# A change to a kernel

A Trainium2 kernel in raw Bass. Each change is traced through the code before it is run; then its result is given, and at the end why.

## The inputs

From the reference program:

~~~python
kernel_name = 'mk_sandwich_d1_jaxref_r8_60c4e7'
~~~

The reference program's inputs, by name, type and shape:

~~~text
L0_attn_x: float32 [2, 1024, 128]
L0_attn_Wq: float32 [128, 1024]
L0_attn_Wk: float32 [128, 1024]
L0_attn_Wv: float32 [128, 1024]
L0_attn_Wo: float32 [1024, 128]
L0_attn_bo: float32 [128]
L0_attn_rel_pos_bias: float32 [16, 128]
L0_ffn_Wfc_s: float32 [128, 512]
L0_ffn_bfc_s: float32 [512]
L0_ffn_Wproj_s: float32 [512, 128]
L0_ffn_bproj_s: float32 [128]
L0_ffn_Wr: float32 [128, 8]
L0_ffn_Wfc: float32 [8, 128, 512]
L0_ffn_bfc: float32 [8, 512]
L0_ffn_Wproj: float32 [8, 512, 128]
L0_ffn_bproj: float32 [8, 128]
~~~

## The kernel

This version passes the check below. Parts that the changes do not touch are left out, as marked.

~~~python
from contextlib import ExitStack
import concourse.bass as bass
from concourse import mybir
def transformer_block(
    nc: bass.Bass,
    x: bass.AP,
    Wqk: bass.AP,
    Wv: bass.AP,
    Wo2: bass.AP,
    bo: bass.AP,
    rel_steps: bass.AP,
    layer_bias: bass.AP,
    Wfc_s: bass.AP,
    Wproj_s: bass.AP,
    Wr: bass.AP,
    W_halves: bass.AP,
    W_bias: bass.AP,
    out: bass.AP,
):
    f32 = mybir.dt.float32
    f32r = mybir.dt.float32r
    i32 = mybir.dt.int32
    u32 = mybir.dt.uint32
    ALU = mybir.AluOpType
    ACT = mybir.ActivationFunctionType
    AX = mybir.AxisListType.X
    P = 128
    B, T, D = x.shape
    H = rel_steps.shape[1]
    HD = Wv.shape[1]
    DH = HD // H
    NB = B * T // P
    QB = T // P
    HI_BY_ACT = 3
    S = B * QB
    CH = 4
    W = CH * P
    NC = QB // CH
    E = Wr.shape[1]
    NE = E + 1
    HID = Wfc_s.shape[1]
    HB = HID // P
    NCH = NB // CH
    HALVES = 2 * E
    TS = 2 * P
    NJ = TS // P
    NT = (2 * B * T + E * (TS - 1)) // TS
    ROW = D + 2
    HI_OF_TILE = 2
    NW = 6
    NO = 4
    RE = B * T
    EA, EB = 7, 2
    ROWS = H * P * (EA + EB)
    assert ROWS >= (E - 1) * RE + (NT - RE // TS) * TS
    EPS = 1e-5
    MASKED = 1e30
    SCALE = -1.0 / DH
    NORMS = ([(0, CH * c) for c in range(NCH)] + [(n, QB * b) for b in range(B) for n in (1, 2)]
             + [(3, CH * c) for c in range(NCH)])
    norms_to = lambda n, lo: NORMS.index((n, lo)) + 1
    assert (P, D, DH, B, NC) == (128, 128, 64, 2, 2)
    LAG_PE = 2
    LAG_ACT = 2
    LAG_DVE = 2
    GROUPS = [1 if i < CH else 2 for i in range(QB)]
    G_UNIT = sum(GROUPS)
    G_HEAD = B * G_UNIT
    def group_of(s, g):
        return (s // QB) * G_UNIT + sum(GROUPS[: s % QB]) + g
    PV_SLOT = {}
    WO_SLOT = {}
    PV0 = [7, 8, 9, 9]
    PV1 = [11, 11, 11, 12, 13, 13, 14, 14]
    WO = [11, 15]
    QK = [0, 1]
    for _b in range(B):
        for _c, _pv in enumerate((PV0, PV1)):
            for _s in sorted(set(_pv)):
                PV_SLOT[QB * _b + _s] = (_b, _c, _pv.index(_s), len(_pv) - _pv[::-1].index(_s))
            WO_SLOT[QB * _b + WO[_c]] = (_b, _c)
    QK_SLOT = {QK[0]: (0, 1, 0), QK[1]: (0, 1, 1), QB + QK[0]: (1, 0, 0), QB + QK[1]: (1, 0, 1)}
    TAIL = max(WO_SLOT) + 1
    SHARED_USE = sorted([(s, "qk", n, b, half) for s, (n, b, half) in QK_SLOT.items()]
                        + [(s % S, "wo", -(s // S), b, c) for s, (b, c) in WO_SLOT.items()])
    assert len({u[0] for u in SHARED_USE}) == len(SHARED_USE)
    v_dram = nc.dram_tensor("v_scratch", (B * T, HD), f32, kind="Internal").ap()
    split_dram = nc.dram_tensor("split_scratch", (HALVES, P, 2 * HID), f32, kind="Internal").ap()
    rows_dram = nc.dram_tensor("rows_scratch", (ROWS, ROW), f32, kind="Internal").ap()
    y_dram = nc.dram_tensor("y_scratch", (2 * B * T + ROWS, D), f32, kind="Internal").ap()
    ctx = ExitStack()
    with ctx:
        def sb(name, shape, dt=f32):
            return ctx.enter_context(nc.sbuf_tensor(name, shape, dt))
        def pb(name, shape):
            return ctx.enter_context(nc.psum_tensor(name, shape, f32))
        def sem(name):
            return ctx.enter_context(nc.semaphore(name))
        x_sb = sb("x_sb", [P, NB, D])
        normed_rows = sb("normed_rows", [P, NB, ROW])
        normed = normed_rows[:, :, 0:D]
        acc = sb("acc", [P, NB, D])
        nT_hi = sb("nT_hi", [P, B * T], f32r)
        nT_lo = sb("nT_lo", [P, B * T], f32r)
        wqk = sb("wqk", [P, H, 2 * DH])
        wqk_hl = sb("wqk_hl", [P, 4 * DH], f32r)
        wqk_hi, wqk_lo = wqk_hl[:, 0:2 * DH], wqk_hl[:, 2 * DH:4 * DH]
        wv = sb("wv", [P, HD])
        wo = sb("wo", [P, H, D])
        far = sb("far", [P, H])
        bias_all = sb("bias_all", [P, H, 2 * P])
        bias_b = [sb(f"bias_{b}", [P, T]) for b in range(B)]
        q_hl = [sb(f"q_hl{b}", [P, T], f32r) for b in range(B)]
        k_hl = [sb(f"k_hl{b}", [P, 2, T], f32r) for b in range(B)]
        v_raw = [sb(f"v_raw{b}", [P, QB, DH]) for b in range(B)]
        v_hl = [sb(f"v_hl{b}", [P, QB, 2 * DH], f32r) for b in range(B)]
        probs = [sb(f"probs{r}", [P, T]) for r in range(4)]
        pT_hi = [sb(f"pT_hi{c}", [P, CH * (c + 1), W], f32r) for c in range(NC)]
        pT_lo = [sb(f"pT_lo{c}", [P, CH * (c + 1), W], f32r) for c in range(NC)]
        oT = [sb(f"oT{c}", [P, W]) for c in range(NC)]
        head_out = [sb(f"head_out{c}", [P, W]) for c in range(NC)]
        row_min = sb("row_min", [P, S])
        row_sum = sb("row_sum", [P, S])
        row_inv = sb("row_inv", [P, S])
        ident = sb("ident", [P, P])
        bo_all = sb("bo_all", [P, D])
        stats = sb("stats", [P, NB, 6])
        mv = sb("mv", [P, NB, 2])
        var_eps = sb("var_eps", [P, NB])
        warm = sb("warm", [P, 1])
        minus_half = sb("minus_half", [P, NB])
        newton = sb("newton", [P, NB])
        rstd = sb("rstd", [P, NB])
        wv_hi = pT_hi[1][:, 0:2, :].rearrange("p a b -> p (a b)")
        wv_lo = pT_lo[1][:, 0:2, :].rearrange("p a b -> p (a b)")
        wfc_raw = v_raw[0][:].rearrange("p a b -> p (a b)")
        wfc_hi, wfc_lo = pT_hi[0][:, 0, :], pT_hi[0][:, 1, :]
        wproj_raw = bias_b[0][:, 0:HB * D].rearrange("p (k d) -> p k d", d=D)
        wproj_hi = pT_hi[0][:, 2, :].rearrange("p (k d) -> p k d", d=D)
        wproj_lo = pT_hi[0][:, 3, :].rearrange("p (k d) -> p k d", d=D)
        flat = lambda a: a.rearrange("p a b -> p (a b)")
        acc_rows = lambda a, c: flat(a[:])[:, c * W:(c + 1) * W]
        half_raw = flat(normed_rows[:])[:, 0:HID]
        half_hl = flat(normed_rows[:])[:, HID:3 * HID].bitcast(f32r)
        rows = [normed_rows[:], flat(bias_all[:])[:, 0:NB * ROW].rearrange("p (t r) -> p t r", r=ROW)]
        halves = lambda a: [a[:, 0:2 * HID], a[:, 2 * HID:4 * HID]]
        tile_w = [halves(flat(k_hl[0][:])), halves(flat(k_hl[1][:])), [q_hl[0][:], q_hl[1][:]],
# ... lines 148 to 194 left out
        logit = sb("logit", [P, NB, E])
        rank = sb("rank", [P, NB, E])
        pick = [sb(f"pick{i}", [P, NB, E]) for i in range(2)]
        order = sb("order", [P, E])
        top = [sb(f"top{i}", [P, NB]) for i in range(2)]
        first = sb("first", [P, NB])
        acc_T = acc[:].rearrange("p t d -> p (t d)")
        offset = sb("offset", [P, NB])
        shift = sb("shift", [P, NB])
        score_ps = pb("score_ps", [P, 2 * T])
        trans_ps = [pb(f"trans_ps{r}", [P, W]) for r in range(2)]
        out_ps = pb("out_ps", [P, W])
        shared_ps = pb("shared_ps", [P, W])
        banks = [score_ps[:, r * W:(r + 1) * W] for r in range(4)]
        turned = [out_ps, shared_ps]
        def scores_at(i):
            return P if i == CH else 0
        def scores_of(i):
            return score_ps[:, i * W:(i + 1) * W] if i < CH else score_ps[:, (i % 2) * T + scores_at(i):(i % 2 + 1) * T]
        def scores_before(i):
            banks_of = lambda j: {j} if j < CH else {2 * (j % 2), 2 * (j % 2) + 1}
            return max(j for j in range(i - QB, i) if banks_of(j % QB) & banks_of(i)) + 1
        act_passed = sem("act_passed")
        dve_passed = sem("dve_passed")
        pool_passed = sem("pool_passed")
        x_loaded = [sem(f"x_loaded{c}") for c in range(NCH)]
        wqk_loaded = sem("wqk_loaded")
        wv_loaded = sem("wv_loaded")
        wo_loaded = sem("wo_loaded")
        bo_loaded = sem("bo_loaded")
        acc_started = sem("acc_started")
        small_loaded = sem("small_loaded")
        bias_loaded = [sem(f"bias_loaded{i}") for i in range(2)]
        var_ready = sem("var_ready")
        root_ready = sem("root_ready")
        ident_ready = sem("ident_ready")
        pool_done = sem("pool_done")
        dve_done = sem("dve_done")
        wqk_scaled = sem("wqk_scaled")
        wv_hi_done = sem("wv_hi_done")
        wv_split = sem("wv_split")
        normed_ready = sem("normed_ready")
        moe_in_ready = sem("moe_in_ready")
        offset_ready = sem("offset_ready")
        out_normed = sem("out_normed")
        nT_psum = sem("nT_psum")
        nT_hi_ready = sem("nT_hi_ready")
        nT_ready = sem("nT_ready")
        v_psum = sem("v_psum")
        v_evac_act = sem("v_evac_act")
        v_evac_dve = sem("v_evac_dve")
        v_stored = [sem(f"v_stored{r}") for r in range(4)]
        late_stored = sem("late_stored")
        zeros_ready = sem("zeros_ready")
        wqk_hi_done = sem("wqk_hi_done")
        wqk_ready = sem("wqk_ready")
        bias_ready = sem("bias_ready")
        v_loaded = [sem(f"v_loaded{b}") for b in range(B)]
        v_hi_done = sem("v_hi_done")
        v_ready = sem("v_ready")
        qk_psum = sem("qk_psum")
        qk_hi = sem("qk_hi")
        qk_lo = sem("qk_lo")
        q_copied = [sem(f"q_copied{b}") for b in range(B)]
        acc_added = sem("acc_added")
        k_copied = [sem(f"k_copied{b}") for b in range(B)]
        scores_ready = sem("scores_ready")
        far_zeroed = sem("far_zeroed")
        min_ready = sem("min_ready")
        probs_ready = sem("probs_ready")
        pT_psum = sem("pT_psum")
        pT_hi_ready = sem("pT_hi_ready")
        pT_ready = sem("pT_ready")
        inv_ready = sem("inv_ready")
        oT_psum = sem("oT_psum")
        far_used = sem("far_used")
        oT_ready = sem("oT_ready")
        wo_psum = sem("wo_psum")
        wo_scaled = sem("wo_scaled")
        moe_w_loaded = sem("moe_w_loaded")
        half_loaded = sem("half_loaded")
        half_hi_done = sem("half_hi_done")
        half_ready = sem("half_ready")
        half_stored = sem("half_stored")
        rows_emptied = sem("rows_emptied")
        empty_moved = sem("empty_moved")
        tables_ready = sem("tables_ready")
        picks_ready = sem("picks_ready")
        rank_psum = sem("rank_psum")
        before_ready = sem("before_ready")
        table_ready = sem("table_ready")
        fields_ready = sem("fields_ready")
        slots_ready = sem("slots_ready")
        rows_named = sem("rows_named")
        rows_copied = sem("rows_copied")
        dispatched = sem("dispatched")
        shared_turned = sem("shared_turned")
        shared_ready = sem("shared_ready")
        tile_w_loaded = [sem(f"tile_w_loaded{i}") for i in range(NW)]
        tile_bias_loaded = [sem(f"tile_bias_loaded{i}") for i in range(NW)]
        tile_rows_loaded = [sem(f"tile_rows_loaded{i}") for i in range(NW)]
        xT_psum = sem("xT_psum")
        xT_hi_ready = sem("xT_hi_ready")
        xT_ready = sem("xT_ready")
        tile_fc_psum = sem("tile_fc_psum")
        tile_hidden = sem("tile_hidden")
        tile_hi_act = sem("tile_hi_act")
        tile_hi_dve = sem("tile_hi_dve")
        tile_lo = sem("tile_lo")
        tile_psum = sem("tile_psum")
        yT_ready = sem("yT_ready")
        y_psum = sem("y_psum")
        y_ready = sem("y_ready")
        y_stored = [sem(f"y_stored{i}") for i in range(NO)]
        y_loaded = [sem(f"y_loaded{c}") for c in range(NCH)]
        y_summed = sem("y_summed")
        wfc_hi_done = sem("wfc_hi_done")
        wfc_ready = sem("wfc_ready")
        wr_ready = sem("wr_ready")
        logit_psum = sem("logit_psum")
        exp_ready = sem("exp_ready")
        logit_ready = sem("logit_ready")
        fc_psum = sem("fc_psum")
        wproj_hi_done = sem("wproj_hi_done")
        wproj_ready = sem("wproj_ready")
        hidden_ready = sem("hidden_ready")
        hidden_hi_act = sem("hidden_hi_act")
        hidden_hi_dve = sem("hidden_hi_dve")
        hidden_lo_ready = sem("hidden_lo_ready")
        moe_psum = sem("moe_psum")
        gated_ready = sem("gated_ready")
        result_ready = sem("result_ready")
        result_stored = sem("result_stored")
        block = ctx.enter_context(nc.Block())
        x_blocks = x.rearrange("b (t p) d -> p (b t) d", p=P)
        out_blocks = out.rearrange("b (t p) d -> p (b t) d", p=P)
        @block.sync
        def _(sp):
            def load_x(c):
                sp.dma_start(x_sb[:, CH * c:CH * (c + 1), :],
                             x_blocks[:, CH * c:CH * (c + 1), :]).then_inc(x_loaded[c], 16)
            load_x(0)
            load_x(1)
            sp.dma_start(wqk[:], Wqk).then_inc(wqk_loaded, 16)
            load_x(2)
            load_x(3)
            sp.dma_start(bias_all[:, 0:1, :], rel_steps[:, 0:1, :]).then_inc(bias_loaded[0], 16)
            sp.dma_start(bias_all[:, 1:H, :], rel_steps[:, 1:H, :]).then_inc(bias_loaded[1], 16)
            sp.dma_start(wo[:], Wo2).then_inc(wo_loaded, 16)
            sp.dma_start(wr[:], Wr).then_inc(small_loaded, 16)
            sp.dma_start(layer_bias_T[:], layer_bias).then_inc(small_loaded, 16)
            def store_v(t):
                sp.wait_ge(v_evac_act, t + 1)
                sp.wait_ge(v_evac_dve, t + 1)
                if t in v_late:
                    for half in range(2):
                        sp.dma_start(v_dram[t * P:(t + 1) * P, half * W:(half + 1) * W], v_half(t, half)).then_inc(late_stored, 16)
                else:
                    sp.dma_start(v_dram[t * P:(t + 1) * P, :], probs[t % 4][:]).then_inc(v_stored[t % 4], 16)
            def load_v(h, b):
                src = bass.AP(v_dram.tensor, h * DH + b * T * HD, [[HD, P], [P * HD, QB], [1, DH]])
                sp.dma_start(v_raw[b][:], src).then_inc(v_loaded[b], 16)
            def place_q(h, b):
                sp.wait_ge(qk_lo, h * (2 * B) + 2 * b + 2)
                for part in range(2):
                    sp.dma_start(q_hl[b][part * DH:(part + 1) * DH, :].bitcast(f32),
                                 k_hl[b][0:DH, part, :].bitcast(f32)).then_inc(q_copied[b], 16)
            def place_k(h, b):
                sp.wait_ge(q_copied[b], h * 32 + 32)
                sp.dma_start(k_hl[b][0:DH, :, :].bitcast(f32), k_hl[b][DH:P, :, :].bitcast(f32))\
                  .then_inc(k_copied[b], 16)
            def load_half(h):
                sp.dma_start(half_raw, bass.AP(W_halves.tensor, h * (P * HID), [[HID, P], [1, HID]])).then_inc(half_loaded, 16)
            def store_half(h):
                sp.wait_ge(half_ready, h + 1)
                sp.dma_start(bass.AP(split_dram.tensor, h * (P * 2 * HID), [[2 * HID, P], [1, 2 * HID]]),
                             half_hl.bitcast(f32)).then_inc(half_stored, 16)
            def store_empty(h):
                sp.wait_ge(empty_moved, h + 1)
                for rows_of, lo, n in ((empty_a, 0, EA), (empty_b, H * P * EA, EB)):
                    sp.dma_start(bass.AP(rows_dram.tensor, lo * ROW + h * (P * n * ROW), [[n * ROW, P], [1, n * ROW]]),
                                 rows_of.rearrange("p j r -> p (j r)")).then_inc(rows_emptied, 16)
            def head(h, last=False):
                if not (isinstance(h, int) and h == 0):
                    sp.wait_ge(v_ready, h * B)
                load_v(h, 1)
                place_q(h, 1)
                place_k(h, 1)
                if not last:
                    sp.wait_ge(v_ready, h * B + 1)
                    load_v(h + 1, 0)
                    place_q(h + 1, 0)
                    place_k(h + 1, 0)
                store_half(h)
                store_empty(h)
                if not last:
                    load_half(h + 1)
            for t in range(NB):
                store_v(t)
                if t == 5:
                    place_q(0, 0)
                if t == 7:
                    place_k(0, 0)
                if t == late - 1:
                    for r in range(4):
                        sp.wait_ge(v_stored[r], 16 * (QB // 4))
                    load_v(0, 0)
            for r in range(4):
                sp.wait_ge(v_stored[r], 16 * (late // 4))
            sp.wait_ge(late_stored, 16 * 2 * len(v_late))
            sp.wait_ge(nT_ready, NCH)
            load_half(0)
            head(0)
            with sp.Fori(1, H - 1) as h:
                head(h)
            head(H - 1, last=True)
            sp.wait_ge(v_ready, (H - 1) * B + 1)
            sp.wait_ge(min_ready, (H - 1) * S + QB)
            sp.dma_start(wfc_raw, Wfc_s).then_inc(moe_w_loaded, 16)
            sp.dma_start(wproj_raw, Wproj_s.rearrange("(k p) n -> p k n", p=P)).then_inc(moe_w_loaded, 16)
            def load_weights(i):
                e = sp.value_load(tile_expert_i[0:1, i:i + 1], min_val=0, max_val=E - 1)
                if i >= NW:
                    sp.wait_ge(yT_ready, i - NW + 1)
                elif i == NW - 2:
                    sp.wait_ge(fc_psum, NCH * HB)
                for part in range(2):
                    sp.dma_start(tile_w[i % NW][part].bitcast(f32),
                                 bass.AP(split_dram.tensor, e * (2 * P * 2 * HID) + part * (P * 2 * HID),
                                         [[2 * HID, P], [1, 2 * HID]])).then_inc(tile_w_loaded[i % NW], 16)
                sp.dma_start(tile_bias[:, i, :], bass.AP(W_bias.tensor, e * (P * 8), [[8, P], [1, 8]]))\
                  .then_inc(tile_bias_loaded[i % NW], 16)
            def load_rows(i):
                first_row = sp.value_load(tile_base_i[0:1, i:i + 1], min_val=0, max_val=ROWS - TS)
                if i >= NW:
                    sp.wait_ge(xT_psum, i - NW + 1)
                sp.dma_start(tile_rows[i], bass.AP(rows_dram.tensor, first_row * ROW, [[ROW, P], [P * ROW, NJ], [1, ROW]]))\
                  .then_inc(tile_rows_loaded[i % NW], 16)
            sp.wait_ge(half_stored, 16 * HALVES)
            sp.wait_ge(scores_ready, H * S)
            sp.wait_ge(oT_psum, H * B * NC)
            sp.wait_ge(table_ready, 1)
            for i in range(NW - 2):
                load_weights(i)
            sp.wait_ge(dispatched, 16 * 2 * NB)
            for i in range(NW - 2):
                load_rows(i)
            for i in range(NW - 2, NT):
                load_weights(i)
                load_rows(i)
            for i in range(NT - NO, NT):
                sp.wait_ge(y_stored[i % NO], 16 * NJ * (i // NO + 1))
            for c in range(NCH):
                for k in range(2):
                    lo = k * B * T + c * W
                    sp.dma_start(y_part[k][:, CH * c:CH * (c + 1), :],
                                 y_dram[lo:lo + W, :].rearrange("(t p) d -> p t d", p=P)).then_inc(y_loaded[c], 16)
            for c in range(NCH):
                sp.wait_ge(result_ready, c + 1)
                sp.dma_start(out_blocks[:, CH * c:CH * (c + 1), :],
                             normed[:, CH * c:CH * (c + 1), :]).then_inc(result_stored, 16)
            sp.wait_ge(result_stored, 16 * NCH)
        @block.gpsimd
        def _(pool):
            own = [0]
            def then_wait(ins):
                own[0] += 1
                ins.then_inc(pool_done, 1)
                pool.wait_ge(pool_done, own[0])
            then_wait(pool.memset(ident[:], 0.0))
            pool.affine_select(out=ident[:], in_=ident[:], compare_op=ALU.not_equal, fill=1.0, base=0,
                               pattern=[[-1, P]], channel_multiplier=1).then_inc(ident_ready, 1)
            def make_tables():
                then_wait(pool.iota(token[:], pattern=[[P, NB]], base=0, channel_multiplier=1))
                then_wait(pool.iota(count_i[:], pattern=[[1, NT]], base=0, channel_multiplier=0))
                then_wait(pool.tensor_copy(count[:], count_i[:]))
                then_wait(pool.tensor_scalar(ones[:], ident[:], 0.0, 1.0, ALU.mult, ALU.add))
                then_wait(pool.tensor_scalar(taken[:, NB * E:(NB + 1) * E], ident[:, 0:E], 0.0, None, ALU.mult))
                then_wait(pool.tensor_copy(before_me[:], ones[:]))
                then_wait(pool.affine_select(out=before_me[:], in_=before_me[:], compare_op=ALU.is_gt, fill=0.0, base=0,
                                             pattern=[[1, P]], channel_multiplier=-1))
                pool.sem_inc(tables_ready, 1)
            def make_empty():
                pool.wait_ge(wv_split, 1)
                for rows_of, lo, n in ((empty_a, 0, EA), (empty_b, H * P * EA, EB)):
                    then_wait(pool.memset(rows_of, 0.0))
                    then_wait(pool.iota(empty_dest[:, 0:n], pattern=[[1, n]], base=2 * B * T + lo, channel_multiplier=n))
                    then_wait(pool.tensor_copy(rows_of[:, :, D + 1].bitcast(i32), empty_dest[:, 0:n]))
            def move_empty(h):
                if isinstance(h, int) and h == 0:
                    pool.sem_inc(empty_moved, 1)
                    return
                pool.wait_ge(rows_emptied, h * 32)
                pool.sem_inc(pool_passed, 1)
                for rows_of, n in ((empty_a, EA), (empty_b, EB)):
                    dest = rows_of[:, :, D + 1].bitcast(i32)
                    last = pool.tensor_scalar(dest, dest, P * n, None, ALU.add)
                last.then_inc(empty_moved, 1)
            def split_half(h):
                pool.wait_ge(half_loaded, h * 16 + 16)
                if not (isinstance(h, int) and h == 0):
                    pool.sem_inc(pool_passed, 1)
                    pool.wait_ge(half_stored, h * 16)
                pool.sem_inc(pool_passed, 1)
                pool.tensor_copy(half_hl[:, 0:HID], half_raw).then_inc(half_hi_done, 1)
                pool.wait_ge(half_hi_done, h + 1)
                pool.sem_inc(pool_passed, 1)
                pool.tensor_tensor(half_hl[:, HID:2 * HID], half_raw, half_hl[:, 0:HID], ALU.subtract).then_inc(half_ready, 1)
            def root(n, lo, hi):
                pool.wait_ge(var_ready, norms_to(n, lo))
                pool.tensor_tensor(rstd[:, lo:hi], var_eps[:, lo:hi], minus_half[:, lo:hi], ALU.pow).then_inc(root_ready, 1)
            def split_wqk(h):
                pool.sem_inc(pool_passed, 1)
                pool.tensor_copy(wqk_hi, wqk[:, h, :]).then_inc(wqk_hi_done, 1)
                pool.wait_ge(wqk_hi_done, h + 1)
                pool.sem_inc(pool_passed, 1)
                pool.tensor_tensor(wqk_lo, wqk[:, h, :], wqk_hi, ALU.subtract).then_inc(wqk_ready, 1)
            def shape_bias(h):
                then_wait(pool.tensor_scalar(bias_all[:, h, :], bias_all[:, h, :], far[:, h:h + 1], SCALE,
                                             ALU.subtract, ALU.mult))
                near = bias_all[:, h, P:2 * P]
                then_wait(pool.affine_select(out=near, in_=near, compare_op=ALU.is_ge, fill=MASKED, base=0,
                                             pattern=[[-1, P]], channel_multiplier=1))
            def take_bias(h, b):
                pool.sem_inc(pool_passed, 1)
                pool.tensor_copy(bias_b[b][:, T - 2 * P:T], bias_all[:, h, :]).then_inc(bias_ready, 1)
            def zero_pads():
                for c in range(NC):
                    for part in (pT_hi, pT_lo):
                        zero = part[c][:, CH * c + CH - 1, (CH - 2) * P:(CH - 1) * P]
                        pool.tensor_scalar(zero, ident[:], 0.0, None, ALU.mult).then_inc(zeros_ready, 1)
            def split_v(h, b):
                n = h * B + b
                pool.wait_ge(v_loaded[b], h * 16 + 16)
                pool.sem_inc(pool_passed, 1)
                pool.tensor_copy(v_hl[b][:, :, 0:DH], v_raw[b][:]).then_inc(v_hi_done, 1)
                pool.wait_ge(v_hi_done, n + 1)
                pool.tensor_tensor(v_hl[b][:, :, DH:2 * DH], v_raw[b][:], v_hl[b][:, :, 0:DH],
                                   ALU.subtract).then_inc(v_ready, 1)
            def add_head(h, b, c):
                n = h * (B * NC) + b * NC + c
                pool.wait_ge(wo_scaled, n + 1)
                if isinstance(n, int) and n == 0:
                    pool.wait_ge(acc_started, B)
                else:
                    pool.wait_ge(acc_added, n)
                blocks = slice(QB * b + CH * c, QB * b + CH * (c + 1))
                pool.tensor_tensor(acc[:, blocks, :], acc[:, blocks, :],
                                   head_out[c][:].rearrange("p (t d) -> p t d", d=D), ALU.add)\
                    .then_inc(acc_added, 1)
            def slot(h, s, carried, last):
                if carried and s + S in WO_SLOT:
                    add_head(h - 1, *WO_SLOT[s + S])
                if s in WO_SLOT:
                    add_head(h, *WO_SLOT[s])
                if s == 1:
                    if carried:
                        pool.wait_ge(min_ready, h * S)
                    take_bias(h, 1)
                if s == 5:
                    pool.wait_ge(qk_psum, h * (2 * B) + 2 * B)
                    if not last:
                        split_wqk(h + 1)
                    if carried:
                        pool.wait_ge(oT_psum, h * (B * NC))
                    split_v(h, 1)
                if s == 0 and not carried:
                    pool.wait_ge(bias_loaded[1], 16)
                    then_wait(pool.tensor_copy(far[:, 1:H], bias_all[:, 1:H, 0]))
                elif not carried:
                    shape_bias(s)
                if s in (QB, QB + 1) and not carried:
                    b = s - QB
                    pool.wait_ge(bo_loaded, 16)
                    pool.wait_ge(late_stored, 16 * 2 * len(v_late))
                    pool.tensor_copy(acc[:, QB * b:QB * (b + 1), :],
                                     bo_all[:].unsqueeze(1).broadcast_to([P, QB, D])).then_inc(acc_started, 1)
                if s == QB and not last:
                    pool.wait_ge(min_ready, h * S + QB)
                    take_bias(h + 1, 0)
                if s == QB + 2:
                    split_half(h)
                if s == QB + 3:
                    move_empty(h)
                if s == QB + 5 and not last:
                    pool.wait_ge(oT_psum, h * (B * NC) + NC)
                    split_v(h + 1, 0)
            then_wait(pool.memset(minus_half[:], -0.5))
            root(0, 0, CH)
            root(0, CH, 2 * CH)
            pool.memset(bias_b[0][:, 0:T - 2 * P], 0.0).then_inc(far_zeroed, 1)
            root(0, 2 * CH, 3 * CH)
            root(0, 3 * CH, 4 * CH)
            pool.wait_ge(wqk_loaded, 16)
            pool.wait_ge(wqk_scaled, 1)
            split_wqk(0)
            pool.memset(bias_b[1][:, 0:T - 2 * P], 0.0).then_inc(far_zeroed, 1)
            zero_pads()
            make_tables()
            pool.wait_ge(nT_ready, NCH)
            make_empty()
            pool.wait_ge(bias_loaded[0], 16)
            then_wait(pool.tensor_copy(far[:, 0:1], bias_all[:, 0:1, 0]))
            shape_bias(0)
            take_bias(0, 0)
            split_v(0, 0)
            for s in range(S):
                slot(0, s, False, False)
            with pool.Fori(1, H - 1) as h:
                for s in range(S):
                    slot(h, s, True, False)
            for s in range(S):
                slot(H - 1, s, True, True)
            def split_wfc():
                pool.wait_ge(moe_w_loaded, 32)
                pool.tensor_copy(wfc_hi, wfc_raw).then_inc(wfc_hi_done, 1)
                pool.wait_ge(wfc_hi_done, 1)
                pool.tensor_tensor(wfc_lo, wfc_raw, wfc_hi, ALU.subtract).then_inc(wfc_ready, 1)
            def split_wproj():
                pool.tensor_copy(wproj_hi, wproj_raw).then_inc(wproj_hi_done, 1)
                pool.wait_ge(wproj_hi_done, 1)
                pool.tensor_tensor(wproj_lo, wproj_raw, wproj_hi, ALU.subtract).then_inc(wproj_ready, 1)
            def name_rows():
                pool.wait_ge(half_stored, 16 * HALVES)
                pool.wait_ge(rows_emptied, 32 * H)
                for i in range(2):
                    pool.tensor_scalar(rows[i][:, :, D + 1].bitcast(i32), token[:], i * B * T, None, ALU.add).then_inc(rows_named, 1)
            def dispatch(b):
                pool.wait_ge(slots_ready, b + 1)
                pool.wait_ge(fields_ready, b + 1)
                pool.wait_ge(rows_named, 2)
                pool.wait_ge(moe_in_ready, QB * (b + 1))
                for i in range(2):
                    if i:
                        pool.wait_ge(rows_copied, b + 1)
                    for t in range(QB * b, QB * (b + 1)):
                        pool.indirect_dma_start(rows_dram, bass.IndirectOffsetOnAxis(slot_u[i][:, t:t + 1], 0),
                                                rows[i][:, t, :], None).then_inc(dispatched, 16)
            def store_tile(i):
                pool.wait_ge(y_ready, i + 1)
                for j in range(NJ):
                    pool.indirect_dma_start(y_dram, bass.IndirectOffsetOnAxis(tile_rows[i][:, j, D + 1:D + 2].bitcast(u32), 0),
                                            tile_out[i % NO][:, j, :], None).then_inc(y_stored[i % NO], 16)
            name_rows()
            pool.wait_ge(small_loaded, 16 * 2)
            then_wait(pool.tensor_copy(wr_hi, wr[:]))
            pool.tensor_tensor(wr_lo, wr[:], wr_hi, ALU.subtract).then_inc(wr_ready, 1)
            root(1, 0, QB)
            for s in range(S, TAIL):
                if s in WO_SLOT:
                    if WO_SLOT[s] == (B - 1, NC - 1):
                        pool.wait_ge(oT_psum, H * B * NC - 1)
                    add_head(H - 1, *WO_SLOT[s])
            root(2, 0, QB)
            root(1, QB, NB)
            split_wfc()
            split_wproj()
            root(2, QB, NB)
            dispatch(0)
            dispatch(1)
            for i in range(NT):
                store_tile(i)
            def sum_parts(c):
                part = slice(CH * c, CH * (c + 1))
                pool.wait_ge(y_loaded[c], 32)
                pool.tensor_tensor(y_part[0][:, part, :], y_part[0][:, part, :], y_part[1][:, part, :], ALU.add).then_inc(y_summed, 1)
            for c in range(NCH):
                if c + 1 < NCH:
                    sum_parts(c + 1)
                root(3, CH * c, CH * (c + 1))
        @block.scalar
        def _(act):
            act.dma_start(wv[:], Wv).then_inc(wv_loaded, 16)
            act.dma_start(bo_all[:], bass.AP(bo.tensor, 0, [[0, P], [1, D]])).then_inc(bo_loaded, 16)
            def nT_evac(n, c):
                act.wait_ge(nT_psum, n * NCH + c + 1)
                act.activation(nT_hi[:, c * W:(c + 1) * W], trans_ps[c % 2][:], ACT.Copy)\
                   .then_inc(nT_hi_ready, 1)
            def split_qk_hi(h, b, half):
                act.wait_ge(qk_psum, h * (2 * B) + 2 * b + half + 1)
                if not (isinstance(h, int) and h == 0):
                    act.wait_ge(scores_ready, h * S + QB * b + QB - S)
                act.activation(k_hl[b][:, 0, half * W:(half + 1) * W], shared_ps[:], ACT.Copy).then_inc(qk_hi, 1)
            def copy_v(t):
                act.wait_ge(v_psum, 2 * t + 1)
                if 4 <= t < late:
                    act.wait_ge(v_stored[t % 4], 16 * (t // 4))
                act.activation(v_half(t, 0), banks[(2 * t) % 4], ACT.Copy).then_inc(v_evac_act, 1)
            act.wait_ge(ident_ready, 1)
            act.activation(warm[:], ident[:, 0:1], ACT.Exp)
            act.wait_ge(wv_loaded, 16)
            act.activation(wv_hi, wv[:], ACT.Copy).then_inc(wv_hi_done, 1)
            nT_evac(0, 0)
            nT_evac(0, 1)
            act.wait_ge(wqk_loaded, 16)
            act.activation(wqk[:, :, 0:DH], wqk[:, :, 0:DH], ACT.Copy, scale=SCALE).then_inc(wqk_scaled, 1)
            copy_v(0)
            copy_v(1)
            nT_evac(0, 2)
            copy_v(2)
            copy_v(3)
            nT_evac(0, 3)
            split_qk_hi(0, 0, 0)
            copy_v(4)
            copy_v(5)
            split_qk_hi(0, 0, 1)
            for t in range(6, NB):
                copy_v(t)
            def exp(h, s):
                n = P * (s % QB + 1)
                if isinstance(h, int) and h == 0 and s < 4:
                    act.wait_ge(v_stored[s], 16 * (late // 4))
                act.wait_ge(min_ready, h * S + s + 1)
                act.activation(probs[s % 4][:, 0:n], scores_of(s % QB)[:, 0:n], ACT.Exp,
                               bias=row_min[:, s:s + 1], scale=-1.0,
                               accum_out=row_sum[:, s:s + 1]).then_inc(probs_ready, 1)
            def split_hi(h, s):
                b, i = divmod(s, QB)
                c, q = divmod(i, CH)
                u = h * (B * NC) + b * NC + c
                used = not (isinstance(u, int) and u < NC)
                if c == 0 and q == 0 and used:
                    act.wait_ge(oT_psum, u - (NC - 1))
                for g in range(GROUPS[i]):
                    if c and used and (q == 0 or g):
                        if g and q == CH - 1:
                            act.wait_ge(oT_psum, u - (NC - 1))
                        else:
                            act.wait_ge(far_used, (h * B + b - 1) * CH + (q + 2 if g else 1))
                    k = group_of(s, g)
                    m = min(CH, i + 1 - CH * g)
                    act.wait_ge(pT_psum, h * G_HEAD + k + 1)
                    act.activation(pT_hi[c][:, CH * g:CH * g + m, q * P:(q + 1) * P],
                                   trans_ps[k % 2][:, 0:m * P].rearrange("p (m q) -> p m q", q=P),
                                   ACT.Copy).then_inc(pT_hi_ready, 1)
            def copy_oT(h, b, c, j0, j1):
                if j1 < CH * (c + 1):
                    return
                act.wait_ge(oT_psum, h * (B * NC) + b * NC + c + 1)
                if isinstance(h, int) and h == 0 and b == 0:
                    act.wait_ge(late_stored, 16 * 2 * len(v_late))
                act.activation(oT[c][:], out_ps[:], ACT.Copy).then_inc(oT_ready, 1)
# ... lines 737 to 757 left out
            def normalise_moe_in(b):
                if b == 0:
                    act.wait_ge(half_stored, 16 * HALVES)
                    act.wait_ge(rows_emptied, 32 * H)
                act.wait_ge(offset_ready, b + 1)
                for t in range(QB * b, QB * (b + 1)):
                    act.activation(normed[:, t, :], x_sb[:, t, :], ACT.Identity, bias=offset[:, t:t + 1],
                                   scale=rstd[:, t:t + 1]).then_inc(moe_in_ready, 1)
# ... lines 766 to 770 left out
            def copy_rows(b):
                blocks = slice(QB * b, QB * (b + 1))
                act.wait_ge(moe_in_ready, QB * (b + 1))
                act.activation(rows[1][:, blocks, 0:D], normed[:, blocks, :], ACT.Copy).then_inc(rows_copied, 1)
            normalise_moe_in(0)
            for c in range(NC):
# ... lines 777 to 779 left out
                def high(k):
                    act.wait_ge(hidden_ready, e * (NCH * HB) + c * HB + k + 1)
                    if k == 0 and not (isinstance(e, int) and e == 0 and c < 2):
                        act.wait_ge(moe_psum, e * NCH + c - 1)
                    act.sem_inc(act_passed, 1)
                    act.activation(hidden_hi[c % 2][k], hidden[c % 2][k], ACT.Copy).then_inc(hidden_hi_act, 1)
# ... lines 786 to 794 left out
            def exp_logits(b):
                blocks = slice(QB * b, QB * (b + 1))
                act.wait_ge(logit_ready, b + 1)
                act.activation(rank[:, blocks, :], logit[:, blocks, :], ACT.Exp).then_inc(exp_ready, 1)
# ... lines 799 to 813 left out
            def tile_in(i):
                act.wait_ge(xT_psum, i + 1)
                if i >= 2:
                    act.wait_ge(tile_fc_psum, (i - 1) * HB)
                act.activation(xT_hi[i % 2], out_ps[:, 0:TS], ACT.Copy).then_inc(xT_hi_ready, 1)
            def tile_units(i):
                def high(k):
                    act.wait_ge(tile_hidden, i * HB + k + 1)
                    if k == 0 and i >= 2:
                        act.wait_ge(tile_psum, i - 1)
                    act.activation(hidden_hi[i % 2][k][:, 0:TS], hidden[i % 2][k][:, 0:TS], ACT.Copy).then_inc(tile_hi_act, 1)
# ... lines 825 to 833 left out
            def tile_result(i):
                act.wait_ge(tile_psum, i + 1)
                if i >= 2:
                    act.wait_ge(y_psum, i - 1)
                act.activation(yT[i % 2], trans_ps[i % 2][:, 0:TS], ACT.Identity,
                               bias=tile_bias[:, i, HB:HB + 1]).then_inc(yT_ready, 1)
# ... lines 840 to 854 left out
        def _(dve):
            own = [0]
            def then_wait(ins):
                own[0] += 1
                ins.then_inc(dve_done, 1)
                dve.wait_ge(dve_done, own[0])
            def moments(src, lo, hi, first=0):
                for t in range(lo, hi):
                    last = dve.bn_stats(stats[:, t, :], src[:, t - first, :])
                then_wait(last)
                for t in range(lo, hi):
                    last = dve.bn_aggr(mv[:, t, :], stats[:, t, :])
                then_wait(last)
                dve.tensor_scalar(var_eps[:, lo:hi], mv[:, lo:hi, 1], EPS, None, ALU.add).then_inc(var_ready, 1)
            def inverse_std(n, lo, hi):
                dve.wait_ge(root_ready, norms_to(n, lo))
                r, v, t = rstd[:, lo:hi], var_eps[:, lo:hi], newton[:, lo:hi]
                then_wait(dve.tensor_tensor(t, r, r, ALU.mult))
                then_wait(dve.scalar_tensor_tensor(out=t, in0=t, scalar=-0.5, in1=v, op0=ALU.mult, op1=ALU.mult))
                then_wait(dve.scalar_tensor_tensor(out=r, in0=t, scalar=1.5, in1=r, op0=ALU.add, op1=ALU.mult))
            def normalise(dst, src, lo, hi, first=0):
                for t in range(lo, hi):
                    last = dve.tensor_scalar(dst[:, t, :], src[:, t - first, :], mv[:, t, 0:1], rstd[:, t:t + 1],
                                             ALU.subtract, ALU.mult)
                return last
            def nT_evac(n, c):
                dve.wait_ge(nT_hi_ready, n * NCH + c + 1)
                dve.tensor_tensor(nT_lo[:, c * W:(c + 1) * W], trans_ps[c % 2][:],
                                  nT_hi[:, c * W:(c + 1) * W], ALU.subtract).then_inc(nT_ready, 1)
            def split_qk_lo(h, b, half):
                cols = slice(half * W, (half + 1) * W)
                dve.wait_ge(qk_hi, h * (2 * B) + 2 * b + half + 1)
                dve.tensor_tensor(k_hl[b][:, 1, cols], shared_ps[:], k_hl[b][:, 0, cols],
                                  ALU.subtract).then_inc(qk_lo, 1)
            def copy_v(t):
                dve.wait_ge(v_psum, 2 * t + 2)
                if 4 <= t < late:
                    dve.wait_ge(v_stored[t % 4], 16 * (t // 4))
                dve.tensor_copy(v_half(t, 1), banks[(2 * t + 1) % 4]).then_inc(v_evac_dve, 1)
# ... lines 894 to 926 left out
            def split_lo(h, s):
                b, i = divmod(s, QB)
                c, q = divmod(i, CH)
                for g in range(GROUPS[i]):
                    k = group_of(s, g)
                    m = min(CH, i + 1 - CH * g)
                    dst = (slice(None), slice(CH * g, CH * g + m), slice(q * P, (q + 1) * P))
                    dve.wait_ge(pT_hi_ready, h * G_HEAD + k + 1)
                    dve.tensor_tensor(pT_lo[c][dst], trans_ps[k % 2][:, 0:m * P].rearrange("p (m q) -> p m q", q=P),
                                      pT_hi[c][dst], ALU.subtract).then_inc(pT_ready, 1)
            def invert_sums(h, b, c, j0, j1):
                if j0 > 0:
                    return
                s = QB * b + CH * c
                dve.wait_ge(probs_ready, h * S + s + CH)
                dve.reciprocal(row_inv[:, s:s + CH], row_sum[:, s:s + CH]).then_inc(inv_ready, 1)
# ... lines 943 to 977 left out
            def add_normed(b):
                lo, hi = QB * b, QB * (b + 1)
                inverse_std(1, lo, hi)
                dve.tensor_tensor(shift[:, lo:hi], mv[:, lo:hi, 0], rstd[:, lo:hi], ALU.mult)
                for t in range(lo, hi):
                    last = dve.scalar_tensor_tensor(out=x_sb[:, t, :], in0=acc[:, t, :],
                                                    scalar=rstd[:, t:t + 1], in1=x_sb[:, t, :],
                                                    op0=ALU.mult, op1=ALU.add)
                then_wait(last)
            def scale_and_offset(n, lo, hi):
                inverse_std(n, lo, hi)
                dve.scalar_tensor_tensor(out=offset[:, lo:hi], in0=mv[:, lo:hi, 0], scalar=-1.0,
                                         in1=rstd[:, lo:hi], op0=ALU.mult, op1=ALU.mult).then_inc(offset_ready, 1)
# ... lines 991 to 1017 left out
            def shared_out(c):
                cols = slice(c * W, (c + 1) * W)
                dve.wait_ge(moe_psum, c + 1)
                dve.tensor_scalar(acc_T[:, cols], trans_ps[c % 2][:], layer_bias_T[:, HB:HB + 1], None, ALU.add)\
                   .then_inc(gated_ready, 1)
            each = lambda a: a.unsqueeze(2).broadcast_to([P, QB, E])
# ... lines 1024 to 1026 left out
            def make_order():
                for k in range(E):
                    last = dve.memset(order[:, k:k + 1], float(E - k))
                then_wait(last)
                dve.wait_ge(tables_ready, 1)
                then_wait(dve.tensor_scalar(fills[:], count[:, 0:E], float(TS), None, ALU.mult))
                then_wait(dve.tensor_tensor(below[:], count[:, 0:E].unsqueeze(2).broadcast_to([P, E, E]),
                                            count[:, 0:E].unsqueeze(1).broadcast_to([P, E, E]), ALU.is_gt))
            def take_logits(b):
                blocks = slice(QB * b, QB * (b + 1))
                dve.wait_ge(logit_psum, b + 1)
                then_wait(dve.tensor_copy(logit[:, blocks, :], parts[:, blocks, 1, :]))
                then_wait(dve.tensor_tensor(logit[:, blocks, :], parts[:, blocks, 0, :], logit[:, blocks, :], ALU.add))
                then_wait(dve.tensor_reduce(top[0][:, blocks], logit[:, blocks, :], AX, ALU.max))
                dve.tensor_tensor(logit[:, blocks, :], logit[:, blocks, :], each(top[0][:, blocks]), ALU.subtract)\
                   .then_inc(logit_ready, 1)
            def choose(b):
# ... lines 1044 to 1060 left out
                for i in range(2):
                    last = dve.tensor_tensor(rows[i][:, blocks, D], top[i][:, blocks], first[:, blocks], ALU.mult)
                last.then_inc(fields_ready, 1)
                if b == 0:
# ... lines 1065 to 1120 left out
            for t in range(NB):
                dve.tensor_scalar(x_sb[:, t, :], x_sb[:, t, :], shift[:, t:t + 1], None, ALU.subtract)
            shared_out(3)
            def tile_in(i):
                dve.wait_ge(xT_hi_ready, i + 1)
                dve.tensor_tensor(xT_lo[i % 2], out_ps[:, 0:TS], xT_hi[i % 2], ALU.subtract).then_inc(xT_ready, 1)
# ... lines 1127 to 1138 left out
            def tile_result(i):
                if i >= NO:
                    dve.wait_ge(y_stored[i % NO], 16 * NJ * (i // NO))
                dve.wait_ge(y_psum, i + 1)
                for j in range(NJ):
                    last = dve.tensor_scalar(tile_out[i % NO][:, j, :], shared_ps[:, j * P:(j + 1) * P],
                                             tile_rows[i][:, j, D:D + 1], None, ALU.mult)
                last.then_inc(y_ready, 1)
            tile_in(0)
# ... lines 1148 to 1155 left out
            def out_moments(c):
                lo, hi = CH * c, CH * (c + 1)
                if c:
                    dve.wait_ge(y_summed, c)
                else:
                    dve.wait_ge(shared_ready, NCH)
                    dve.wait_ge(y_loaded[0], 32)
                    then_wait(dve.tensor_tensor(acc[:, lo:hi, :], acc[:, lo:hi, :], y_part[1][:, lo:hi, :], ALU.add))
                then_wait(dve.tensor_tensor(acc[:, lo:hi, :], acc[:, lo:hi, :], y_part[0][:, lo:hi, :], ALU.add))
                moments(acc, lo, hi)
            def add_x(c):
                lo, hi = CH * c, CH * (c + 1)
                dve.wait_ge(out_normed, c + 1)
                dve.tensor_tensor(normed[:, lo:hi, :], normed[:, lo:hi, :], x_sb[:, lo:hi, :], ALU.add)\
                   .then_inc(result_ready, 1)
# ... lines 1171 to 1180 left out
        def _(pe):
            def three(dst, w_hi, w_lo, m_hi, m_lo, start=True, stop=True):
                pe.matmul(dst, w_hi, m_hi, start=start, stop=False)
                pe.matmul(dst, w_hi, m_lo, start=False, stop=False)
                return pe.matmul(dst, w_lo, m_hi, start=False, stop=stop)
            def transposes(n, c):
                if n:
                    pe.wait_ge(moe_in_ready, CH * (c + 1))
                else:
                    pe.wait_ge(normed_ready, c + 1)
                if n or c >= 2:
                    pe.wait_ge(nT_ready, n * NCH + c - 1)
                for j in range(CH):
                    last = pe.transpose(trans_ps[c % 2][:, j * P:(j + 1) * P], normed[:, CH * c + j, :], ident[:])
                last.then_inc(nT_psum, 1)
            def project_qk(h, b, half):
                pe.wait_ge(wqk_ready, h + 1)
                cols = slice(b * T + half * W, b * T + (half + 1) * W)
                three(shared_ps[:], wqk_hi, wqk_lo, nT_hi[:, cols], nT_lo[:, cols]).then_inc(qk_psum, 1)
            pe.wait_ge(ident_ready, 1)
            def values_of_all(t):
# ... lines 1202 to 1205 left out
                for half in range(2):
                    if t >= 2:
                        pe.wait_ge(v_evac_act if half == 0 else v_evac_dve, t - 1)
                    cols, rows = slice(half * W, (half + 1) * W), slice(t * P, (t + 1) * P)
                    three(banks[(2 * t + half) % 4], nT_hi[:, rows], nT_lo[:, rows],
                          wv_hi[:, cols], wv_lo[:, cols]).then_inc(v_psum, 1)
            def keep_busy(n, bank=out_ps):
                for j in range(n):
                    pe.transpose(bank[:, (j % CH) * P:(j % CH + 1) * P], ident[:], ident[:])
# ... lines 1215 to 1289 left out
            def project_out(h, b, c, j0, j1):
                if isinstance(h, int) and h == 0 and (b, c, j0) == (0, 0, 0):
                    pe.wait_ge(wo_loaded, 16)
                if j0 == 0:
                    pe.wait_ge(oT_ready, h * (B * NC) + b * NC + c + 1)
                for j in range(j0, j1):
                    last = pe.matmul(shared_ps[:, j * P:(j + 1) * P], oT[c][:, j * P:(j + 1) * P],
                                     wo[:, h, :], start=True, stop=True)
                if j1 == CH:
                    last.then_inc(wo_psum, 1)
# ... lines 1300 to 1347 left out
            def logits(b):
                if b == 0:
                    pe.wait_ge(wr_ready, 1)
                else:
                    pe.wait_ge(logit_ready, b)
                for t in range(QB * b, QB * (b + 1)):
                    for part in (nT_hi, nT_lo):
                        last = pe.matmul(out_ps[:, 2 * E * t:2 * E * t + 4 * DH], part[:, t * P:(t + 1) * P],
                                         wqk_hl[:], start=part is nT_hi, stop=part is nT_lo)
                last.then_inc(logit_psum, 1)
            def hidden_units(e, c, i):
                for k in range(HB):
                    if not (isinstance(e, int) and e == 0 and c == 0):
                        pe.wait_ge(hidden_ready, e * (NCH * HB) + (c - 1) * HB + k + 1)
                    ws, ts = slice(k * P, (k + 1) * P), slice(c * W, (c + 1) * W)
                    three(banks[k], wfc_hi[:, ws], wfc_lo[:, ws], nT_hi[:, ts], nT_lo[:, ts])\
                        .then_inc(fc_psum, 1)
            def second_layer(e, c, i):
                pe.wait_ge(hidden_lo_ready, e * (NCH * HB) + c * HB + HB)
                if c == 0:
                    pe.wait_ge(wproj_ready, e + 1)
                if not (isinstance(e, int) and e == 0 and c < 2):
                    pe.wait_ge(gated_ready, e * NCH + c - 1)
                for k in range(HB):
                    last = three(trans_ps[c % 2][:], wproj_hi[:, k, :], wproj_lo[:, k, :],
                                 hidden_hi[c % 2][k], hidden_lo[c % 2][k], start=k == 0, stop=k == HB - 1)
                last.then_inc(moe_psum, 1)
# ... lines 1375 to 1401 left out
            def tile_in(i):
                pe.wait_ge(tile_rows_loaded[i % NW], 16 * (i // NW + 1))
                if i:
                    pe.wait_ge(xT_ready, i)
                else:
                    pe.wait_ge(shared_ready, NCH - 1)
                for j in range(NJ):
                    last = pe.transpose(out_ps[:, j * P:(j + 1) * P], tile_rows[i][:, j, 0:D], ident[:])
                last.then_inc(xT_psum, 1)
# ... lines 1411 to 1433 left out
            def tile_result(i):
                pe.wait_ge(yT_ready, i + 1)
                if i:
                    pe.wait_ge(y_ready, i)
                else:
                    pe.wait_ge(shared_ready, NCH)
                for j in range(NJ):
                    last = pe.transpose(shared_ps[:, j * P:(j + 1) * P], yT[i % 2][:, j * P:(j + 1) * P], ident[:])
                last.then_inc(y_psum, 1)
# ... lines 1443 to 1478 left out
_INS = ["x", "Wqk", "Wv", "Wo2", "bo", "rel_steps", "layer_bias", "Wfc_s", "Wproj_s", "Wr", "W_halves", "W_bias"]
def kernel(**inputs):
# ... lines 1481 to 1492 left out
    span = g["rel_pos_bias"].shape[1]
    steps = _np.clip(_np.arange(2 * span)[None, :] - _np.arange(span)[:, None] - 1, 0, span - 1)
    g["rel_steps"] = g["rel_pos_bias"][:, steps].transpose(1, 0, 2)
    g["layer_bias"] = _np.concatenate([g["bfc_s"].reshape(-1, width), g["bproj_s"].reshape(1, width)], axis=0).T
# ... lines 1497 to 1499 left out
    by_unit = g["bfc"].reshape(experts, wide // width, width)
    g["W_bias"] = _np.concatenate([by_unit, g["bproj"][:, None, :], _np.zeros_like(by_unit[:, :3])], axis=1).transpose(0, 2, 1)
    arrays, args = {}, []
    for name in _INS:
        a = _np.ascontiguousarray(g[name])
        arrays[f"in_{name}"] = a
        args.append(nc.dram_tensor(f"in_{name}", a.shape, _mybir.dt.from_np(a.dtype), kind="ExternalInput").ap())
    shape = g["x"].shape
    args.append(nc.dram_tensor("out_0", shape, _mybir.dt.float32, kind="ExternalOutput").ap())
# ... lines 1509 to 1512 left out
~~~

## The check

Each version is built for the chip and then run in the instruction-level simulator with its race detector on. The run must end, and the outputs must be finite and agree with the reference within bounds. A version can fail by a data race, a semaphore race, a deadlock, NaN or inf, wrong values, a read of memory that it has not written, or a refusal by the build. The simulator fills memory that was never written with NaN and refuses most reads of bytes that still belong to an earlier tile. The race detector takes semaphore waits and drains, with what follows from them, as order. Queue order serves between TensorE's matmuls and transposes, except in the row-tile case below; on another engine it does not order a compute instruction's write after an earlier compute instruction's read, whatever the distance. It also counts as data races, when nothing orders them, two engines on one PSUM bank and 32-partition quadrant, reads included; two matmuls from different row tiles of one tiling mode into one bank and quadrant; and two Pool instructions in which different Q7 cores both read or both write the same 16 partitions, the cores being counted from each operand's start partition. A wait on an engine's compute instruction covers its earlier compute instructions. Most reads of SBUF or PSUM bytes last written under another tensor's name are refused, padding included.

## Change 1, to the kernel above

~~~diff
--- before.py
+++ after.py
@@ -49,6 +49,7 @@
     HI_OF_TILE = 2
     NW = 6
     NO = 4
+    RING = 2
     RE = B * T
     EA, EB = 7, 2
     ROWS = H * P * (EA + EB)
@@ -287,7 +288,7 @@
         slots_ready = sem("slots_ready")
         rows_named = sem("rows_named")
         rows_copied = sem("rows_copied")
-        dispatched = sem("dispatched")
+        dispatched = [sem(f"dispatched{r}") for r in range(RING)]
         shared_turned = sem("shared_turned")
         shared_ready = sem("shared_ready")
         tile_w_loaded = [sem(f"tile_w_loaded{i}") for i in range(NW)]
@@ -436,7 +437,8 @@
             sp.wait_ge(table_ready, 1)
             for i in range(NW - 2):
                 load_weights(i)
-            sp.wait_ge(dispatched, 16 * 2 * NB)
+            for r in range(RING):
+                sp.wait_ge(dispatched[r], 16 * 2 * NB // RING)
             for i in range(NW - 2):
                 load_rows(i)
             for i in range(NW - 2, NT):
@@ -628,8 +630,11 @@
                     if i:
                         pool.wait_ge(rows_copied, b + 1)
                     for t in range(QB * b, QB * (b + 1)):
+                        n = B * QB * b + QB * i + t - QB * b
+                        if n >= RING:
+                            pool.wait_ge(dispatched[n % RING], 16 * (n // RING))
                         pool.indirect_dma_start(rows_dram, bass.IndirectOffsetOnAxis(slot_u[i][:, t:t + 1], 0),
-                                                rows[i][:, t, :], None).then_inc(dispatched, 16)
+                                                rows[i][:, t, :], None).then_inc(dispatched[n % RING], 16)
             def store_tile(i):
                 pool.wait_ge(y_ready, i + 1)
                 for j in range(NJ):
~~~

### Trace

1. The hunks, in order.
   - Hunk 1 adds the Python constant `RING = 2`.
   - Hunk 2 turns the single semaphore `dispatched` into a list of two.
   - Hunk 3 replaces the SP wait `sp.wait_ge(dispatched, 16 * 2 * NB)` with one wait per list element, each for `16 * 2 * NB // RING`.
   - Hunk 4, in the Pool function `dispatch`, computes an index `n`. It waits on `dispatched[n % RING]` when `n >= RING`, and increments that same element. The buffers touched are `rows[i]`, `slot_u[i]` and `rows_dram`. No tensor, PSUM bank or shape changes.

2. Constants. `NC = QB // CH`, and the assert demands `NC == 2`. With `CH = 4` this gives QB = 8 and T = 1024. With B = 2, NB = 16. The total number of dispatch DMAs is 2 batches × 2 copies × 8 blocks = 32.

3. Is `n` a gapless count in issue order? The line is `n = B * QB * b + QB * i + t - QB * b`.
   - b=0, i=0, t=0..7 gives n = 0..7.
   - b=0, i=1, t=0..7 gives n = 8..15.
   - b=1, i=0, t=8..15 gives 16 + 0 + t − 8 = 16..23.
   - b=1, i=1 gives 24..31.

   The factor `B` equals the number of copies only because both are 2, and the assert fixes B. Every value from 0 to 31 is used once, in issue order.

4. Can the new waits be satisfied, and do they cover the right DMA?
   - n=0 and n=1 have no wait.
   - n=2 waits `dispatched[0]` ≥ 16, which n=0 supplies.
   - n=3 waits `dispatched[1]` ≥ 16, supplied by n=1.
   - n=16 waits `dispatched[0]` ≥ 128. The earlier even values 0..14 are 8 DMAs, giving 128.
   - n=31 waits `dispatched[1]` ≥ 240. The earlier odd values 1..29 are 15 DMAs, giving 240.

   Each threshold equals everything issued so far on that semaphore, so no wait lies beyond what has been issued.

5. Could different increments meet a wait? The Trainium skill's DMA page warns that two DMAs in flight on one semaphore can satisfy an intermediate threshold with a mixture of partial completions. Here DMA n issues on its semaphore only after all n//2 earlier ones have delivered their full 16. At most one DMA per semaphore is in flight, so the threshold has one possible set of increments. Splitting by parity is what makes an intermediate wait sound.

6. SP's final count. `16 * 2 * NB // RING` evaluates left to right: 16·2·16 = 512, and 512 // 2 = 256. Evens are 16 DMAs and odds are 16 DMAs, hence 256 on each element. Both are reached exactly, and SP still sees all 32 scatters landed before `load_rows(0)` reads `rows_dram`.

7. Does blocking Pool in the middle of dispatch close a cycle? Entry waits (`slots_ready`, `fields_ready`, `rows_named`, `moe_in_ready`) and `rows_copied` are as before. The added waits need only DMAs already issued, and those DMAs wait on no engine. `add_head` and both calls of `root(2, ...)` precede `dispatch(0)`, so their producers are not held up. `root(3, ...)` and `store_tile` come after it and already needed the dispatch to be finished through SP's loads. ScalarE's `copy_rows(b)` needs `moe_in_ready`, which is not a product of dispatch. No cycle arises on the printed lines.

8. Data order. The removed semaphore protected `rows_dram` reads by SP, and step 6 keeps that. Writers of `rows[i]` before the scatter are still covered by `rows_named`, `fields_ready`, `moe_in_ready` and `rows_copied`. The later reuse of `normed` for the result lies behind `y_loaded`, which SP issues after both dispatch waits. Scatters that used to overlap freely are now more ordered; no edge disappears. Earlier `store_empty` writes remain covered by `pool.wait_ge(rows_emptied, 32 * H)`.

9. Resources and names. The printed semaphores add up to about 143 with the new one, below the 256 the Trainium skill gives per NeuronCore, of which some are reserved; any created in the left-out lines are unseen. `n` is local to `dispatch`, while `r` in SP is a plain loop name already used that way. The indirect DMA stays on GpSimd with unchanged operands. Uses of `dispatched` in left-out lines (`choose`, `find_slots`, `turn_shared` and others) cannot be seen; every printed use is converted.

10. Weighing. No fault was found. The riskiest new element is the wait on a shared DMA semaphore at intermediate values. It is closed by `pool.wait_ge(dispatched[n % RING], 16 * (n // RING))` together with the gapless `n`. The forecast is that the changed version should pass, only with less overlap between scatters.

Verdict before the run: it passes the check (chance of passing: 95 in 100).

### Result

The version passed the check. It also gave the right result on a Trainium2 chip.

## Why change 1 passed

A near version failed with a semaphore race:

~~~text
SemaphoreRace: Pool (I-1584) waits for semaphore $183 dispatched >= 16, which can be met by Pool (I-1572) (incremented it to 16) and also by Pool (I-1581) (incremented it to 64): on hardware the wait may pass after either.
~~~

From that version to this one:

~~~diff
--- before.py
+++ after.py
@@ -50,5 +50,5 @@
     NW = 6
     NO = 4
-    AHEAD = 3
+    RING = 2
     RE = B * T
     EA, EB = 7, 2
@@ -289,5 +289,5 @@
         rows_named = sem("rows_named")
         rows_copied = sem("rows_copied")
-        dispatched = sem("dispatched")
+        dispatched = [sem(f"dispatched{r}") for r in range(RING)]
         shared_turned = sem("shared_turned")
         shared_ready = sem("shared_ready")
@@ -438,5 +438,6 @@
             for i in range(NW - 2):
                 load_weights(i)
-            sp.wait_ge(dispatched, 16 * 2 * NB)
+            for r in range(RING):
+                sp.wait_ge(dispatched[r], 16 * 2 * NB // RING)
             for i in range(NW - 2):
                 load_rows(i)
@@ -621,7 +622,4 @@
                 for i in range(2):
                     pool.tensor_scalar(rows[i][:, :, D + 1].bitcast(i32), token[:], i * B * T, None, ALU.add).then_inc(rows_named, 1)
-            def behind(n):
-                if n > AHEAD:
-                    pool.wait_ge(dispatched, 16 * (n - AHEAD))
             def dispatch(b):
                 pool.wait_ge(slots_ready, b + 1)
@@ -633,7 +631,9 @@
                         pool.wait_ge(rows_copied, b + 1)
                     for t in range(QB * b, QB * (b + 1)):
-                        behind(2 * QB * b + QB * i + t - QB * b)
+                        n = B * QB * b + QB * i + t - QB * b
+                        if n >= RING:
+                            pool.wait_ge(dispatched[n % RING], 16 * (n // RING))
                         pool.indirect_dma_start(rows_dram, bass.IndirectOffsetOnAxis(slot_u[i][:, t:t + 1], 0),
-                                                rows[i][:, t, :], None).then_inc(dispatched, 16)
+                                                rows[i][:, t, :], None).then_inc(dispatched[n % RING], 16)
             def store_tile(i):
                 pool.wait_ge(y_ready, i + 1)
~~~

The riskiest lines are the new waits at intermediate counts, `pool.wait_ge(dispatched[n % RING], 16 * (n // RING))`.

The index `n` runs 0 to 31 in issue order. Before DMA n goes out, Pool waits for the whole sum of the n // 2 earlier DMAs on that semaphore: 16 at n=2, 128 at n=16, 240 at n=31. Only one DMA per semaphore is ever in flight, so each threshold has one set of increments that can meet it. SP then waits for 256 on each of the two, which is 16 DMAs of 16.

The near version kept one semaphore and waited `16 * (n - AHEAD)` with `AHEAD = 3`. Its first wait, at n=4, asks for 16 while DMAs 0 to 3 may all be in flight, 64 in total. The message gives those values: >= 16 can be met by I-1572 (to 16) and by I-1581 (to 64), likely DMAs 0 and 3.

The rule comes from the message and from the Trainium skill's DMA page: engines finish independently, so with DMAs in flight on one semaphore an intermediate value does not say which has landed. The kernel before the change waited only for the total, 512, where no mixture is possible. This version's pass on the chip was run; the near version on a chip is not run.

The trace in hindsight. The forecast was right. Step 5 decided it, finding at most one DMA in flight per semaphore, with the thresholds of step 4 as its base. Recounted: n = 0..31 without a gap, 128 at n=16, 240 at n=31, 256 per semaphore for SP, 143 printed semaphores. Step 9 rested partly on left-out lines for other uses of `dispatched` and for further semaphores; the build and the pass settle that none of them breaks this version. The pass also settles step 7's question of a cycle.

To carry over. When waits at intermediate counts are added to a stream of DMAs, check that each threshold equals everything issued so far on that semaphore, or that every issued increment it leaves out is ordered after the ones it counts; a window of several DMAs in flight can have one semaphore per slot, as here.
